# Rework of the prologue: W_in staging widened to sixteen slots on overlaid memory, casts shared between ScalarE and GpSimd, filter and bias steps reordered

A Trainium2 kernel in raw Bass for eight cores, reviewed for correctness before it was run.

## The reference

~~~python
import numpy as np
import jax
import jax.numpy as jnp
def _softmax(x, axis=-1):
    return jax.nn.softmax(x, axis=axis)
def _gelu(x):
    return jax.nn.gelu(x, approximate=True)
def _silu(x):
    return jax.nn.silu(x)
def _sigmoid(x):
    return jax.nn.sigmoid(x)
def _layernorm(x, axis=-1, eps=1e-5):
    m = jnp.mean(x, axis=axis, keepdims=True)
    v = jnp.var(x, axis=axis, keepdims=True)
    return (x - m) / jnp.sqrt(v + eps)
def _scatter_add(tgt, idx, src, axis=0):
    return tgt.at[idx].add(src)
def _segment_sum(src, seg, n):
    return jax.ops.segment_sum(src, seg, n)
kernel_name = 'mk_seq_postln_d1_jaxref_1024_2b0b7f'
def setup_inputs(seed: int = 0):
    np.random.seed(seed)
    _w = jnp.asarray
    def _L0_attn_setup():
        import jax, jax.numpy as jnp
        import numpy as np
        D_MODEL = 1024
        KERNEL_SIZE = 128
        ORDER = 2
        B, T = (4, 2048)
        def _layernorm(x, gamma, beta, eps=1e-05):
            mu = jnp.mean(x, axis=-1, keepdims=True)
            var = jnp.mean(jnp.square(x - mu), axis=-1, keepdims=True)
            return (x - mu) * jax.lax.rsqrt(var + eps) * gamma + beta
        def _fft_conv(y_bdt, kernel, T):
            K = kernel.shape[-1]
            kpad = jnp.pad(kernel, ((0, 0), (0, 0), (0, max(0, T - K))))[:, :, :T]
            n = 2 * T
            y_f = jnp.fft.rfft(y_bdt, n=n)
            k_f = jnp.fft.rfft(kpad, n=n)
            conv = jnp.fft.irfft(y_f * k_f, n=n)[:, :, :T]
            return conv
        key = jax.random.key(seed)
        ks = jax.random.split(key, 8)
        x = jax.random.normal(ks[0], (B, T, D_MODEL), dtype=jnp.float32)
        W_in = jax.random.normal(ks[1], (D_MODEL, D_MODEL * (ORDER + 1)), dtype=jnp.float32) * (1.0 / np.sqrt(D_MODEL))
        b_in = jnp.zeros((D_MODEL * (ORDER + 1),), dtype=jnp.float32)
        k0 = jax.random.normal(ks[2], (1, D_MODEL, KERNEL_SIZE), dtype=jnp.float32) * 0.02
        k1 = jax.random.normal(ks[3], (1, D_MODEL, KERNEL_SIZE), dtype=jnp.float32) * 0.02
        gamma = jnp.ones((D_MODEL,), dtype=jnp.float32)
        beta = jnp.zeros((D_MODEL,), dtype=jnp.float32)
        W_out = jax.random.normal(ks[4], (D_MODEL, D_MODEL), dtype=jnp.float32) * (1.0 / np.sqrt(D_MODEL))
        b_out = jnp.zeros((D_MODEL,), dtype=jnp.float32)
        return {'x': x, 'W_in': W_in, 'b_in': b_in, 'k0': k0, 'k1': k1, 'gamma': gamma, 'beta': beta, 'W_out': W_out, 'b_out': b_out}
    _L0_attn_in = _L0_attn_setup()
    def _L0_ffn_setup():
        import jax, jax.numpy as jnp
        import numpy as np
        EPS_NORM = 1e-08
        EPS_Q = 1e-05
        def rmsnorm(x, w):
            v = jnp.mean(jnp.square(x.astype(jnp.float32)), axis=-1, keepdims=True)
            x_hat = x * jax.lax.rsqrt(v + EPS_NORM)
            return (x_hat * w).astype(x.dtype)
        def activation_quant(x):
            scale = 127.0 / jnp.clip(jnp.max(jnp.abs(x), axis=-1, keepdims=True), EPS_Q, None)
            return jnp.clip(jnp.round(x * scale), -128, 127) / scale
        def weight_quant(w):
            scale = 1.0 / jnp.clip(jnp.mean(jnp.abs(w)), EPS_Q, None)
            return jnp.clip(jnp.round(w * scale), -1, 1) / scale
        def bitlinear(x, norm_w, w):
            x_norm = rmsnorm(x, norm_w)
            x_q = x_norm + jax.lax.stop_gradient(activation_quant(x_norm) - x_norm)
            w_q = w + jax.lax.stop_gradient(weight_quant(w) - w)
            return jnp.einsum('bsd,hd->bsh', x_q, w_q)
        key = jax.random.key(seed)
        k1, k2, k3 = jax.random.split(key, 3)
        dim, hidden = (1024, 4096)
        return {'x': jax.random.normal(k1, (4, 2048, dim), dtype=jnp.float32), 'norm1_w': jnp.ones((dim,), jnp.float32), 'w1': jax.random.normal(k2, (hidden, dim), jnp.float32) * 0.02, 'act_scale': jnp.ones((1,), jnp.float32), 'act_bias': jnp.zeros((1,), jnp.float32), 'norm2_w': jnp.ones((hidden,), jnp.float32), 'w2': jax.random.normal(k3, (dim, hidden), jnp.float32) * 0.02}
    _L0_ffn_in = _L0_ffn_setup()
    _d = {
        "L0_attn_x": _L0_attn_in["x"],
        "L0_attn_W_in": _L0_attn_in["W_in"],
        "L0_attn_b_in": _L0_attn_in["b_in"],
        "L0_attn_k0": _L0_attn_in["k0"],
        "L0_attn_k1": _L0_attn_in["k1"],
        "L0_attn_gamma": _L0_attn_in["gamma"],
        "L0_attn_beta": _L0_attn_in["beta"],
        "L0_attn_W_out": _L0_attn_in["W_out"],
        "L0_attn_b_out": _L0_attn_in["b_out"],
        "L0_ffn_norm1_w": _L0_ffn_in["norm1_w"],
        "L0_ffn_w1": _L0_ffn_in["w1"],
        "L0_ffn_act_scale": _L0_ffn_in["act_scale"],
        "L0_ffn_act_bias": _L0_ffn_in["act_bias"],
        "L0_ffn_norm2_w": _L0_ffn_in["norm2_w"],
        "L0_ffn_w2": _L0_ffn_in["w2"],
    }
    _x0 = _d["L0_attn_x"]
    _d["L0_attn_x"] = jax.random.normal(jax.random.fold_in(jax.random.key(seed), 1), (4, 4096, 1024), dtype=_x0.dtype)
    del _x0
    return _d
def reference(L0_attn_x, L0_attn_W_in, L0_attn_b_in, L0_attn_k0, L0_attn_k1, L0_attn_gamma, L0_attn_beta, L0_attn_W_out, L0_attn_b_out, L0_ffn_norm1_w, L0_ffn_w1, L0_ffn_act_scale, L0_ffn_act_bias, L0_ffn_norm2_w, L0_ffn_w2):
    def _L0_attn_ref(x, W_in, b_in, k0, k1, gamma, beta, W_out, b_out):
        import jax, jax.numpy as jnp
        import numpy as np
        D_MODEL = 1024
        KERNEL_SIZE = 128
        ORDER = 2
        B, T = (4, 2048)
        def _layernorm(x, gamma, beta, eps=1e-05):
            mu = jnp.mean(x, axis=-1, keepdims=True)
            var = jnp.mean(jnp.square(x - mu), axis=-1, keepdims=True)
            return (x - mu) * jax.lax.rsqrt(var + eps) * gamma + beta
        def _fft_conv(y_bdt, kernel, T):
            K = kernel.shape[-1]
            kpad = jnp.pad(kernel, ((0, 0), (0, 0), (0, max(0, T - K))))[:, :, :T]
            n = 2 * T
            y_f = jnp.fft.rfft(y_bdt, n=n)
            k_f = jnp.fft.rfft(kpad, n=n)
            conv = jnp.fft.irfft(y_f * k_f, n=n)[:, :, :T]
            return conv
        Bn, Tn, Dn = x.shape
        residual = x
        xn = _layernorm(x, gamma, beta)
        proj = (xn @ W_in + b_in).reshape(Bn, Tn, ORDER + 1, Dn)
        v = proj[:, :, 0, :]
        y = jnp.transpose(v, (0, 2, 1))
        for i, kern in enumerate((k0, k1)):
            xi = jnp.transpose(proj[:, :, i + 1, :], (0, 2, 1))
            y = _fft_conv(y, kern, Tn) * xi
        y = jnp.transpose(y, (0, 2, 1))
        y = y @ W_out + b_out
        return residual + y
    def _L0_ffn_ref(x, norm1_w, w1, act_scale, act_bias, norm2_w, w2):
        import jax, jax.numpy as jnp
        import numpy as np
        EPS_NORM = 1e-08
        EPS_Q = 1e-05
        def rmsnorm(x, w):
            v = jnp.mean(jnp.square(x.astype(jnp.float32)), axis=-1, keepdims=True)
            x_hat = x * jax.lax.rsqrt(v + EPS_NORM)
            return (x_hat * w).astype(x.dtype)
        def activation_quant(x):
            scale = 127.0 / jnp.clip(jnp.max(jnp.abs(x), axis=-1, keepdims=True), EPS_Q, None)
            return jnp.clip(jnp.round(x * scale), -128, 127) / scale
        def weight_quant(w):
            scale = 1.0 / jnp.clip(jnp.mean(jnp.abs(w)), EPS_Q, None)
            return jnp.clip(jnp.round(w * scale), -1, 1) / scale
        def bitlinear(x, norm_w, w):
            x_norm = rmsnorm(x, norm_w)
            x_q = x_norm + jax.lax.stop_gradient(activation_quant(x_norm) - x_norm)
            w_q = w + jax.lax.stop_gradient(weight_quant(w) - w)
            return jnp.einsum('bsd,hd->bsh', x_q, w_q)
        h = bitlinear(x, norm1_w, w1)
        h = act_scale * jnp.square(jax.nn.relu(h)) + act_bias
        y = bitlinear(h, norm2_w, w2)
        return y
    x = L0_attn_x
    x = _layernorm(x + _L0_attn_ref(x, L0_attn_W_in, L0_attn_b_in, L0_attn_k0, L0_attn_k1, L0_attn_gamma, L0_attn_beta, L0_attn_W_out, L0_attn_b_out), axis=-1)
    x = _layernorm(x + _L0_ffn_ref(x, L0_ffn_norm1_w, L0_ffn_w1, L0_ffn_act_scale, L0_ffn_act_bias, L0_ffn_norm2_w, L0_ffn_w2), axis=-1)
    return x
~~~

## The kernel before

This version passed the check below.

Parts that the change does not touch are left out, as marked.

~~~python
import numpy as np
import ml_dtypes
import concourse.bass as bass
import concourse.mybir as mybir
from concourse.bass_utils import run_bass_kernel_spmd
F32 = mybir.dt.float32
BF16 = mybir.dt.bfloat16
F16 = mybir.dt.float16
F8 = mybir.dt.float8e4
OP = mybir.AluOpType
ACT = mybir.ActivationFunctionType
AX = mybir.AxisListType.X
BFnp = ml_dtypes.bfloat16
D = 1024
OPROJ = 3072
HID = 4096
KS = 128
TILE = 128
NHALO = 2
NT = 16
NALL = NHALO + NT
NWELEM = float(HID * D)
_TRIG_NAMES = ("wf1a", "wf1b", "wf2a", "wf2b", "winv1", "nwinv1", "winv2",
               "mc", "mi", "mb")
def _phase_pair(phase_int, sgn):
    P = np.mod(phase_int, 256).astype(np.int64)
    S = np.asarray(sgn, np.float64).copy()
    quarter = (P % 64 == 0)
    v0 = np.select([P == 0, P == 64, P == 128, P == 192], [0.0, 1.0, 0.0, -1.0])
    S = np.where(quarter, S * v0, S)
    P = np.where(quarter, 64, P)
    return P.astype(np.float32), S.astype(np.float32)
def _host_consts():
    N = 256
# ... lines 35 to 37 left out
    def put(name, phase, sgn):
        P, S = _phase_pair(phase, np.broadcast_to(np.asarray(sgn, np.float64),
# ... lines 40 to 64 left out
    phi = kk * f
    sgi = np.full((KS, 128), -1.0)
    sgi[:, 0] = 0.0
    put("mi", phi, sgi)
    phb = kk * f + 64
    phb[:, 0:1] = 128 * kk + 64
    put("mb", phb, 1.0)
    c["trig_p"] = np.concatenate([c.pop("P_" + n) for n in _TRIG_NAMES], axis=1).astype(BFnp)
    c["trig_s"] = np.concatenate([c.pop("SGN_" + n) for n in _TRIG_NAMES], axis=1).astype(BFnp)
    c["ones_sq"] = np.ones((128, 128), np.float32)
    return c
NKEEP = 3
_CONST_SPECS = (("trig_p", [128, 1280], BF16), ("trig_s", [128, 1280], BF16),
                ("ones_sq", [128, 128], F32))
_ENGS = ("tensor", "vector", "scalar", "gpsimd", "sync")
_DMA_LANES = {"DS": 12, "DQ": 12}
_SEMS = (("T", "V", "S", "Q")
         + tuple(f"DS{i}" for i in range(_DMA_LANES["DS"]))
         + tuple(f"DQ{i}" for i in range(_DMA_LANES["DQ"])))
_INC = {"tensor": "T", "vector": "V", "scalar": "S", "gpsimd": "Q"}
class Sch:
    def __init__(self):
        self.ops = {e: [] for e in _ENGS}
        self.cnt = {s: 0 for s in _SEMS}
        self.lane = {"DS": 0, "DQ": 0}
    @staticmethod
    def _flat(toks):
        out = []
        def rec(d):
            if not d:
                return
            if isinstance(d, tuple) and len(d) == 2 and isinstance(d[0], str):
                out.append(d)
                return
            for x in d:
                rec(x)
        rec(tuple(toks))
        return tuple(out)
    def op(self, eng, fn, after=(), inc=True):
        sem = _INC[eng] if inc else None
        if sem:
            self.cnt[sem] += 1
        self.ops[eng].append((fn, self._flat(after), sem, 1))
        return (sem, self.cnt[sem]) if sem else None
    def dma(self, eng, out, in_, after=(), **kw):
        q = "DQ" if eng == "gpsimd" else "DS"
        sem = f"{q}{self.lane[q]}"
        self.lane[q] = (self.lane[q] + 1) % _DMA_LANES[q]
        after = self._flat(after)
        if self.cnt[sem] > 0:
            after = after + ((sem, self.cnt[sem]),)
        self.cnt[sem] += 16
        self.ops[eng].append((lambda e: e.dma_start(out=out, in_=in_, **kw), after, sem, 16))
        return (sem, self.cnt[sem])
    def everything(self):
        return tuple((s, v) for s, v in self.cnt.items() if v > 0)
    def replay(self, eng_name, e, sems):
        waited = {}
        for fn, after, sem, by in self.ops[eng_name]:
            need = {}
            for s, v in after:
# ... lines 126 to 134 left out
            if sem:
                inst.then_inc(sems[sem], by)
class Arena:
    def __init__(self, nc):
# ... lines 139 to 150 left out
def build_nc():
    nc = bass.Bass("TRN2", target_bir_lowering=False)
    dram = {}
    def din(name, shape, dtype=F32):
        dram[name] = nc.dram_tensor(name, shape, dtype, kind="ExternalInput").ap()
        return dram[name]
    x_own = din("x_own", [NT * TILE, D])
    x_halo = din("x_halo", [NHALO * TILE, D])
    hm = din("hm", [128, NHALO])
    W_in = din("W_in", [D, OPROJ])
    b_in = din("b_in", [1, OPROJ])
    kT_d = [din("k0_t", [KS, D]), din("k1_t", [KS, D])]
    gamma_t = din("gamma_t", [128, 8])
    beta_t = din("beta_t", [128, 8])
    W_out = din("W_out", [D, D])
    b_out = din("b_out", [1, D])
    nw1_r = din("nw1_r", [1, D])
    w1_t = din("w1_t", [D, HID])
# ... lines 169 to 174 left out
    out_d = nc.dram_tensor("out", [NT * TILE, D], F32, kind="ExternalOutput").ap()
    sc_xp = nc.dram_tensor("sc_xp", [NT * TILE, D], BF16, kind="Internal").ap()
    ar = Arena(nc)
    A = ar.alloc
    ones_sq = A("ones_sq", [128, 128], F32)
# ... lines 180 to 185 left out
    ln = {p: A("ln" + p, [128, 5 * NALL], F32) for p in "12"}
    xp_t = [A("xp0", [128, D], BF16)]
    stat = A("stat", [128, 8 * NT], F32)
    ch = A("ch", [128, 8 * 2 * NT], F32)
    mv3 = A("mv3", [128, 5 * NT], F32)
    bnst = A("bnst", [128, 24], F32)
    ss2 = A("ss2", [128, 4 * NT], F32)
    am2 = A("am2", [128, 4 * NT], F32)
    stg = [A(f"stg{i}", [128, 1024], F32) for i in range(2)]
    o_wq1 = ar.cur
    wq1 = A("wq1", [128, 8 * HID], F8)
    o_wq2 = ar.cur
    wq2a = A("wq2a", [128, 16 * D], F8)
    o_free = ar.cur
    Wg = [A(f"Wg{g}", [128, 8 * D], BF16) for g in range(3)]
    Wo = A("Wo", [128, 8 * D], BF16)
    o_K = ar.cur
    Ktab = [[A(f"K{k}{n}", [128, D], BF16) for n in "CIB"] for k in range(2)]
    o_beff = ar.cur
    beff = [A(f"beff{g}", [128, D], BF16) for g in range(3)]
    bo = A("bo", [128, D], BF16)
    o_xr = ar.cur
    xr = [A(f"xr{i}", [128, D], F32) for i in range(6)]
    o_xn = ar.cur
    xn = A("xn", [128, D], BF16)
    sink = A("sink", [128, D], BF16)
    xnT = [A(f"xnT{i}", [128, D], BF16) for i in range(3)]
    o_v = ar.cur
    v_b = [A(f"v{i}", [128, D], BF16) for i in range(2)]
    x1_b = A("x1b", [128, D], BF16)
    o_x2 = ar.cur
    x2_b = A("x2b", [128, D], BF16)
    o_y1 = ar.cur
    y1 = [A(f"y1_{i}", [128, D], BF16) for i in range(2)]
    y2 = A("y2", [128, D], BF16)
    y2T = A("y2T", [128, D], BF16)
    Pb = [A(f"Pb{i}", [128, D], BF16) for i in range(4)]
    xpo = A("xpo", [128, D], BF16)
    ar.cur = o_wq1
    wst = [A(f"wst{i}", [128, D], F32) for i in range(8)]
    ar.cur = o_wq2
    stg += [A(f"stg{i}", [128, 1024], F32) for i in range(2, 6)]
    ar.cur = o_free + 8 * D * 2
    tg = [A(f"tg{i}", [128, 1280], BF16) for i in range(2)]
    tg += [A(f"tg{i}", [128, 1280], F32) for i in range(2, 5)]
    ar.cur = o_x2
    trigk = A("trigk", [128, 3 * 128], F32)
    gamma_s = A("gamma_s", [128, 8], F32)
    beta_s = A("beta_s", [128, 8], F32)
    assert ar.cur <= o_x2 + D * 2
    ar.cur = o_free
    wq2b = A("wq2b", [128, 16 * D], F8)
    ar.cur = o_free + 8 * D
    t1 = [A("t1_0", [128, D], F32)]
    sqj = [A("sqj0", [128, D], BF16)]
    q16 = [A("q16_0", [128, D], F16)]
    assert ar.cur == o_free + 8 * D * 2
    t1.append(A("t1_1", [128, D], F32))
    sqj.append(A("sqj1", [128, D], BF16))
    q16 += [A(f"q16_{i}", [128, D], F16) for i in (1, 2)]
    xp_t += [A(f"xp{i}", [128, D], BF16) for i in (1, 2)]
    xq2o = [A("xq2o0", [128, D], BF16)]
    assert ar.cur == o_free + 16 * D * 2
    nw2r = A("nw2r", [128, HID], BF16)
    xq2o.append(A("xq2o1", [128, D], BF16))
    xq1T1 = A("xq1T1", [128, D], BF16)
    assert ar.cur <= o_free + 24 * D * 2
    ar.cur = o_K
    t2f = {2: A("t2f2", [128, D], F32)}
    ar.cur = o_K + 3 * D * 2
    t2f[3] = A("t2f3", [128, D], F32)
    ar.cur = o_beff
    t2f[0], t2f[1] = (A(f"t2f{i}", [128, D], F32) for i in range(2))
    ar.cur = o_xr
    stg += [A(f"stg{i}", [128, 1024], F32) for i in (6, 7)]
    r1s = [A(f"r1s{i}", [128, D], F32) for i in range(2)]
    ar.cur = o_xn
    xq1 = A("xq1", [128, D], BF16)
    nw1r = A("nw1r", [128, D], BF16)
    xq1T = [A("xq1T0", [128, D], BF16), xq1T1]
    ar.cur = o_v
    xq2T = [A(f"xq2T{i}", [128, D], BF16) for i in range(4)]
    assert ar.cur == o_y1
    out_t = A("outb", [128, D], F32)
    sch = Sch()
    op, dma = sch.op, sch.dma
    from contextlib import ExitStack
    ctx = ExitStack()
    ps = [ctx.enter_context(nc.psum_tensor(f"ps{i}", [128, 1024], F32)) for i in range(4)]
    sems = {s: ctx.enter_context(nc.semaphore("sem_" + s)) for s in _SEMS}
    free = {}
    F = free.get
    turn = [0, 1, 2, 3]
    def rot():
        i = turn.pop(0)
        turn.append(i)
        return i, F(f"ps{i}")
    def half(i, h):
        return ps[i][:, h * 512:(h + 1) * 512]
    def act(out, in_, func, after=(), **kw):
        return op("scalar", lambda e: e.activation(out, in_, func, **kw), after)
    def tt(out, a, b, o, after=()):
        return op("vector", lambda e: e.tensor_tensor(out, a, b, o), after)
    def ts(out, a, s1, s2, o0, o1=None, after=()):
        if o1 is None:
            return op("vector", lambda e: e.tensor_scalar(out, a, s1, None, o0), after)
        return op("vector", lambda e: e.tensor_scalar(out, a, s1, s2, o0, o1), after)
    def stt(out, a, s, b, o0, o1, after=()):
        return op("vector", lambda e: e.scalar_tensor_tensor(out, a, s, b, o0, o1), after)
    def table(sid, after=()):
        op("scalar", lambda e: e.add_instruction(mybir.InstLoadActFuncSet(
# ... lines 297 to 300 left out
    for _i, _funcs in enumerate(get_activation_tables(nc.m.arch).values()):
        fs = set(_funcs)
        if sin_set is None and ACT.Sin in fs:
            sin_set = _i
        if log_set is None and {ACT.Identity, ACT.Square, ACT.Relu, ACT.Abs, ACT.Sign,
                                ACT.Ln, ACT.Exp}.issubset(fs):
            log_set = _i
    MAGIC = 12582912.0
    tok_c = None
    for i, val in enumerate((1e-5, 1e-8, -MAGIC)):
        tok_c = op("vector", (lambda i, val: lambda e: e.memset(cc[:, i:i + 1], val))(i, val))
    eps5, eps8, nmagic = (cc[:, i:i + 1] for i in range(3))
    def xsrc(j):
        return x_halo[j * TILE:(j + 1) * TILE, :] if j < NHALO else \
            x_own[(j - NHALO) * TILE:(j - NHALO + 1) * TILE, :]
    tok_x, tok_ln1, tok_xn, tok_xnT, tok_xadd = {}, {}, {}, {}, {}
    tok_v, tok_x1, tok_x2, tok_y1, tok_y2, tok_y2T = {}, {}, {}, {}, {}, {}
    tok_r, tok_ln2, tok_st, out_ps = {}, {}, {}, {}
    def xload(j):
        tok_x[j] = dma("sync", xr[j % 6][:], xsrc(j), (F(f"xr{j % 6}"),))
    tok_bt = dma("sync", beta_s[:], beta_t)
    tok_gm = dma("sync", gamma_s[:], gamma_t)
    tok_tp = dma("sync", tg[0][:], dram["c_trig_p"])
    acc = (stg[0], stg[1], stg[5])
    tok_bin = []
    for g in range(3):
        z = op("vector", (lambda g: lambda e: e.memset(acc[g][:], 0.0))(g))
        tok_bin.append(dma("sync", acc[g][0:1, :], b_in[:, g * D:(g + 1) * D], (z,)))
    tok_ts = dma("sync", tg[1][:], dram["c_trig_s"])
    tok_kT = [dma("sync", stg[2 + k_][:], kT_d[k_]) for k_ in range(2)]
    xload(0)
    xload(1)
    tok_ones = dma("sync", ones_sq[:], dram["c_ones_sq"])
    tok_hm = dma("sync", hm_s[:], hm)
    tok_wst = [None] * 24
    def wst_load(p, after=()):
        g, c = divmod(p, 8)
        tok_wst[p] = dma("gpsimd", wst[p % 8][:],
                         W_in[c * 128:(c + 1) * 128, g * D:(g + 1) * D], after)
    for p in range(8):
        wst_load(p)
    _tp = 2.0 * np.pi
    _chi = float(np.float32(_tp / 256.0))
    _clo = float(np.float32(_tp / 256.0 - np.float64(_chi)))
    _thi = float(np.float32(_tp))
    _tlo = float(np.float32(_tp - np.float64(_thi)))
    tok_trig = {}
    def trig_sin():
        tP, tA, tB, tC = (tg[i][:] for i in (0, 2, 3, 4))
        k = ts(tA, tP, _chi, None, OP.mult, after=(tok_tp,))
        k = stt(tB, tP, _clo, tA, OP.mult, OP.add, (k,))
        k = ts(tA, tP, 128.5, None, OP.is_gt, after=(k,))
        k = stt(tC, tA, -_thi, tB, OP.mult, OP.add, (k,))
        k = stt(tB, tA, -_tlo, tC, OP.mult, OP.add, (k,))
        tok_trig["s"] = act(tC, tB, ACT.Sin, (k,))
        table(log_set)
    def trig_signs():
        k = tok_trig["s"]
        tok_trig["k"] = tt(trigk[:], tg[4][:, 896:1280], tg[1][:, 896:1280], OP.mult, (k, tok_ts))
        tok_trig["f"] = tt(trig[:], tg[4][:, 0:896], tg[1][:, 0:896], OP.mult)
        free["tg"] = tok_trig["f"]
    wf = {n: trig[:, i * 128:(i + 1) * 128] for i, n in enumerate(_TRIG_NAMES[:7])}
    km = [trigk[:, i * 128:(i + 1) * 128] for i in range(3)]
    def rsqrt(tmp, dst, src, n, eps, after):
        a = act(tmp, src, ACT.Ln, (after, tok_c), scale=1.0 / n, bias=eps)
        return act(dst, tmp, ACT.Exp, (a,), scale=-0.5)
    def ln_parts(pre, j, buf, dst, junk, after, dst_free=()):
        nmu, sq, lv, rs, nmr = (ln[pre][:, 5 * j + i:5 * j + i + 1] for i in range(5))
        a = act(junk[:], buf[:], ACT.Identity, after, scale=-1.0 / D, accum_out=nmu)
        if junk is sink:
            free["sink"] = a
        yield
        b = act(junk[:], buf[:], ACT.Square, (a, F("sink") if junk is sink else None), bias=nmu, accum_out=sq)
        if junk is sink:
            free["sink"] = b
        yield
        b = rsqrt(lv, rs, sq, D, eps5, b)
        b = act(nmr, nmu, ACT.Identity, (b,), scale=rs)
        yield act(dst[:], buf[:], ACT.Identity, (b, dst_free), scale=rs, bias=nmr)
    def ln1(j, between=(0, 0)):
        x, T = xr[j % 6], xnT[j % 3]
        parts = ln_parts("1", j, x, xn, sink, (tok_x[j], F("sink")), F("xn"))
        for k in between:
            next(parts)
            work(k)
        tok_xn[j] = next(parts)
        if j < NHALO:
            free[f"xr{j % 6}"] = tok_xn[j]
        tok_xnT[j] = dma("sync", T[:].rearrange("p (j r) -> p j r", j=8), xn[:],
                         (tok_xn[j], F(f"xnT{j % 3}")), transpose=True)
        free["xn"] = tok_xnT[j]
    tok_wg = [None] * 3
    tok_beff = [None] * 3
    tok_cast, tok_acc = [None] * 24, [None] * 24
    def refill(p):
        if tok_cast[p] and tok_acc[p]:
            if p + 8 < 24:
                wst_load(p + 8, (tok_cast[p], tok_acc[p]))
            else:
                jload[p - 16] = dma("gpsimd", wst[p - 16][:], w_piece(0, p - 16)[0],
                                    (tok_cast[p], tok_acc[p]))
    def cast(p):
        g, c = divmod(p, 8)
        tok_cast[p] = tok_wg[g] = act(
            Wg[g][:, c * D:(c + 1) * D], wst[p % 8][:], ACT.Identity,
            (tok_wst[p], tok_gm, F("tg") if g else None), scale=gamma_s[:, c:c + 1])
        refill(p)
    def beta_sum(p):
        g, c = divmod(p, 8)
        w = wst[p % 8]
        tok_acc[p] = stt(acc[g][:], w[:], beta_s[:, c:c + 1], acc[g][:], OP.mult, OP.add,
                         (tok_wst[p], tok_acc[p - 1] if c else (tok_bt, tok_bin[g])))
        refill(p)
    def bias(g):
        i, fr = rot()
        mm = None
        for h in range(2):
            mm = op("tensor", (lambda h: lambda e: e.matmul(
                half(i, h), ones_sq[:], acc[g][:, h * 512:(h + 1) * 512], start=True,
                stop=True))(h), (fr, tok_acc[8 * g + 7], tok_ones), inc=(h == 1))
        tok_beff[g] = act(beff[g][:], ps[i][:], ACT.Identity, (mm,))
        free[f"ps{i}"] = tok_beff[g]
        free[f"stg{(0, 1, 5)[g]}"] = mm
        if g == 2:
            free["wst"] = (tok_cast[23], tok_acc[23])
            free["x2"] = (tok_K[0], tok_K[1], tok_cast[23], tok_acc[23])
    tok_K = [None, None]
    def filter_part(k_, n):
        i, fr = rot()
        mm = None
        for h in range(2):
            mm = op("tensor", (lambda h: lambda e: e.matmul(
                half(i, h), km[n], stg[2 + k_][:, h * 512:(h + 1) * 512],
                start=True, stop=True))(h), (fr, tok_trig["k"], tok_kT[k_]), inc=(h == 1))
        tok_K[k_] = act(Ktab[k_][n][:], ps[i][:], ACT.Identity, (mm,))
        free[f"ps{i}"] = tok_K[k_]
        free[f"stg{2 + k_}"] = mm
    def project(j, g):
        i, fr = rot()
        mm = None
        for h in range(2):
            for c in range(8):
                mm = op("tensor", (lambda h, c: lambda e: e.matmul(
                    half(i, h), xnT[j % 3][:, c * 128:(c + 1) * 128],
                    Wg[g][:, c * D + h * 512:c * D + (h + 1) * 512],
                    start=(c == 0), stop=(c == 7)))(h, c),
                    (tok_xnT[j], tok_wg[g], fr) if h == 0 and c == 0 else (),
                    inc=(h == 1 and c == 7))
        if g == (2 if j >= 2 else j):
            free[f"xnT{j % 3}"] = mm
        return i, mm
    v_ps = {}
    def proj_v(j, out=True):
        v_ps[j] = project(j, 0)
        if j == NALL - 1:
# ... lines 456 to 458 left out
    def proj_v_out(j):
        i, mm = v_ps[j]
        dst = v_b[j % 2]
        t = tt(dst[:], ps[i][:], beff[0][:], OP.add, (mm, tok_beff[0], F(f"v{j % 2}")))
        free[f"ps{i}"] = t
        if j < NHALO:
            t = ts(dst[:], dst[:], hm_s[:, j:j + 1], None, OP.mult, after=(t, tok_hm))
        tok_v[j] = t
    def proj_gate(j, g):
        i, mm = project(j, g)
        dst = (x1_b, x2_b)[g - 1]
        t = tt(dst[:], ps[i][:], beff[g][:], OP.add, (mm, tok_beff[g], F(f"x{g}")))
        free[f"ps{i}"] = t
        (tok_x1, tok_x2)[g - 1][j] = t
        if j == NALL - 1:
            seam(g, mm, t)
    def conv_fwd(k_, prev, cur, tp, tc):
        banks = []
        for a, b in (("wf1a", "wf1b"), ("wf2a", "wf2b")):
            i, fr = rot()
            mm = None
            for h in range(2):
                s = slice(h * 512, (h + 1) * 512)
                op("tensor", (lambda a, i, h, s: lambda e: e.matmul(
                    half(i, h), wf[a], prev[:, s], start=True, stop=False))(a, i, h, s),
                    (fr, tp, tok_trig["f"]), inc=False)
                mm = op("tensor", (lambda b, i, h, s: lambda e: e.matmul(
                    half(i, h), wf[b], cur[:, s], start=False, stop=True))(b, i, h, s),
                    (tc,), inc=(h == 1))
            banks.append((i, mm))
        return banks
    def conv_prod(k_, banks):
        toks = []
        for n, (re, tab) in enumerate(((0, 0), (0, 1), (1, 1), (1, 2))):
            i, mm = banks[re]
            toks.append(tt(Pb[n][:], ps[i][:], Ktab[k_][tab][:], OP.mult,
                           (mm, tok_K[k_], F(f"Pb{n}"))))
            free[f"ps{i}"] = toks[-1]
        free[f"K{k_}"] = toks[-1]
        return toks
    def conv_inv(toks):
        i, fr = rot()
        mm = None
        for n, w in enumerate(("winv1", "winv2", "nwinv1", "winv2")):
            for h in range(2):
                s = slice(h * 512, (h + 1) * 512)
                mm = op("tensor", (lambda n, w, h, s: lambda e: e.matmul(
                    half(i, h), wf[w], Pb[n][:, s], start=(n == 0), stop=(n == 3),
                    skip_group_check=True))(n, w, h, s),
                    (fr, toks[n]), inc=(n == 3 and h == 1))
        for n in range(4):
            free[f"Pb{n}"] = mm
        return i, mm
    def gate1(j, i, mm):
        tok_y1[j] = tt(y1[j % 2][:], ps[i][:], x1_b[:], OP.mult,
                       (mm, tok_x1[j], F(f"y1_{j % 2}")))
        free[f"ps{i}"] = tok_y1[j]
        free["x1"] = tok_y1[j]
    def gate2(j, i, mm):
        tok_y2[j] = tt(y2[:], ps[i][:], x2_b[:], OP.mult, (mm, tok_x2[j], F("y2")))
        free[f"ps{i}"] = tok_y2[j]
        free["x2"] = tok_y2[j]
        tok_y2T[j] = dma("sync", y2T[:].rearrange("p (j r) -> p j r", j=8), y2[:],
                         (tok_y2[j], F("y2T")), transpose=True)
        free["y2"] = tok_y2T[j]
    def project_out(j):
        i, fr = rot()
        mm = None
        for h in range(2):
            for c in range(8):
                mm = op("tensor", (lambda h, c: lambda e: e.matmul(
                    half(i, h), y2T[:, c * 128:(c + 1) * 128],
                    Wo[:, c * D + h * 512:c * D + (h + 1) * 512],
                    start=(c == 0), stop=(c == 7)))(h, c),
                    (tok_y2T[j], tok_wo, fr) if h == 0 and c == 0 else (),
                    inc=(h == 1 and c == 7))
        free["y2T"] = mm
        out_ps[j] = (i, mm)
    def residual(j):
        i, mm = out_ps[j]
        b = xr[j % 6]
        tok_r[j] = stt(b[:], b[:], 2.0, ps[i][:], OP.mult, OP.add, (mm, tok_xadd[j]))
        free[f"ps{i}"] = tok_r[j]
    def w_piece(w, n):
        if w == 0:
            c, dc = divmod(n, 8)
            return (w1_t[dc * 128:(dc + 1) * 128, c * 1024:(c + 1) * 1024],
                    wq1[:, dc * HID + c * 1024:dc * HID + (c + 1) * 1024])
        return (w2_t[n * 128:(n + 1) * 128, :],
                (wq2a, wq2b)[n // 16][:, (n % 16) * D:(n % 16 + 1) * D])
    w1_order = [8 * c + dc for dc in range(8) for c in range(4)]
    w2_order = list(range(NKEEP, 32)) + list(range(NKEEP))
    jobs = [("sum", 0, n) for n in range(32)] + [("sum", 1, n) for n in w2_order[:4]]
    for n in range(28):
        jobs += [("round", 0, w1_order[n]), ("sum", 1, w2_order[4 + n])]
    jobs += [("round", 0, n) for n in w1_order[28:]]
    jobs += [("round", 1, n) for n in range(32)]
    def kept(kind, w, n):
        return n < (8, NKEEP)[w]
    last_use = {4: -6, 2: -5, 3: -4, 0: -3, 1: -2, 5: -1, 6: 100, 7: 108}
    jbuf, jnext, first = [None] * 128, [None] * 128, []
    for k_, (kind, w, n) in enumerate(jobs):
        if kept(kind, w, n) and (w == 0 or kind == "round"):
            continue
        may = [b for b in range(8) if last_use[b] < k_]
        if kind == "round" and w == 1:
            may = [b for b in may if not 2 <= b < 6 or n < 4 * (b - 2)]
        b = min(may, key=lambda b: last_use[b])
        jbuf[k_] = b
        if last_use[b] < 0 or jbuf[last_use[b]] != b and b > 5:
            first.append(k_)
        else:
            jnext[last_use[b]] = k_
        last_use[b] = k_
        if kept(kind, w, n):
            last_use[b] = jobs.index(("round", w, n))
            jbuf[last_use[b]] = b
    jload = [None] * 128
    tok_wsum = [[None] * 32, [None] * 32]
    tok_wqd = {}
    tok_scale = [None, None]
    njob = [0]
    def job_buf(k_):
        kind, w, n = jobs[k_]
        return (wst[n], "wst") if kept(kind, w, n) and w == 0 else \
            (stg[jbuf[k_]], f"stg{jbuf[k_]}")
    def job_load(k_):
        kind, w, n = jobs[k_]
        buf, name = job_buf(k_)
        jload[k_] = dma("gpsimd", buf[:], w_piece(w, n)[0], (F(name),))
    tok_u = {}
    def whole(k_):
        kind, w, n = jobs[k_]
        if kind == "round" and k_ not in tok_u:
            assert tok_scale[w] and jload[k_]
            b = job_buf(k_)[0]
            tok_u[k_] = op("gpsimd", lambda e: e.tensor_scalar(
                b[:], b[:], wq[w][:, 1:2], MAGIC, OP.mult, OP.add), (jload[k_], tok_scale[w]))
    def work(count):
        for k_ in range(njob[0], min(128, njob[0] + count)):
            kind, w, n = jobs[k_]
            b, name = job_buf(k_)
            whole(k_)
            if k_ + 1 < 128 and tok_scale[jobs[k_ + 1][1]]:
                whole(k_ + 1)
            if kind == "sum" and kept(kind, w, n):
                t = act(sink[:], b[:], ACT.Abs, (jload[k_], F("sink")),
                        accum_out=wsum[w][:, n:n + 1])
                free["sink"] = tok_wsum[w][n] = jload[jobs.index(("round", w, n))] = t
                continue
            if kind == "sum":
                t = act(b[:], b[:], ACT.Abs, (jload[k_],), accum_out=wsum[w][:, n:n + 1])
                tok_wsum[w][n] = t
            else:
                dst = w_piece(w, n)[1]
                if w == 0:
                    over = free["wst"], None if n < 8 else tok_wqd[0, n % 8]
                else:
                    over = F(f"stg{2 + n // 4}") if n < 16 else \
                        free["Wg0"] if n < 24 else free["q1_0"]
                t = act(dst, b[:], ACT.Sign, (tok_u[k_], tok_c, over), bias=nmagic,
# ... lines 620 to 638 left out
    def col(buf, n, t, i):
        return buf[:, n * t + i:n * t + i + 1]
    def round_to(dst, src, m_col, toks, h=None):
        if h is None:
            h = 1 + n16[0] % 2
# ... lines 644 to 758 left out
    def add_stats(t):
        d = Dn[t]
        i = 2 + t % 2
        a = stt(out_t[:], ps[i][:], d["k"], xp_t[t % 3][:], OP.mult, OP.add,
                (d["mm"], d["tk"], F("outb")))
        free[f"ps{i}"] = a
        free[f"xp{t % 3}"] = a
        bs = bnst[:, 12 * (t % 2):12 * (t % 2) + 12]
        for h in range(2):
            b = op("vector", (lambda h: lambda e: e.bn_stats(
                bs[:, h * 6:(h + 1) * 6], out_t[:, h * 512:(h + 1) * 512]))(h), (a,))
        b = op("vector", lambda e: e.bn_aggr(mv3[:, 5 * t:5 * t + 2], bs), (b,))
        d["mv"] = ts(mv3[:, 5 * t:5 * t + 1], mv3[:, 5 * t:5 * t + 1], -1.0, None, OP.mult,
                     after=(b,))
    def norm(t):
        nmu, var, lv, rs, nmr = (col(mv3, 5, t, i) for i in range(5))
        a = rsqrt(lv, rs, var, 1, eps5, Dn[t]["mv"])
        a = act(nmr, nmu, ACT.Identity, (a,), scale=rs)
        a = act(out_t[:], out_t[:], ACT.Identity, (a,), bias=nmr, scale=rs)
        free["outb"] = dma("sync", out_d[t * TILE:(t + 1) * TILE, :], out_t[:], (a,))
    def seam(g, mm, t):
        for b in (("t1_1", "sqj1", "q16_1", "q16_2", "xp1", "xp2", "xq2o0") if g == 1 else
                  ("xq2o1", "xq1T1")):
            free[b] = mm
        if g == 2:
            tok_nw2.append(dma("gpsimd", nw2r[:], nw2_r[0, :].partition_broadcast(128), (mm,)))
            free["t2f0"] = free["t2f1"] = (t, tok_xadd[NALL - 1])
    def ln2(j, between=(0, 0)):
        b = xr[j % 6]
        parts = ln_parts("2", j, b, xpo, xpo, (tok_r[j], F("xpo")))
        for k in between:
            next(parts)
            work(k)
        free[f"xr{j % 6}"] = t = next(parts)
        if j + 6 < NALL:
            xload(j + 6)
        tok_st[j] = dma("sync", sc_xp[(j - NHALO) * TILE:(j - NHALO + 1) * TILE, :], xpo[:], (t,))
        free["xpo"] = tok_st[j]
    def first_fwd(i):
        f1 = conv_fwd(0, v_b[(i - 1) % 2], v_b[i % 2], tok_v[i - 1], tok_v[i])
        free[f"v{(i + 1) % 2}"] = free["v"] = f1[1][1]
        return conv_prod(0, f1)
    def first_inv(i, p1):
        gate1(i, *conv_inv(p1))
    def bias_out(j):
        tok_xadd[j] = op("gpsimd", lambda e: e.tensor_tensor(
            xr[j % 6][:], xr[j % 6][:], bo[:], OP.add), (tok_xn[j], tok_boh))
    def step(i, mean=None):
        if mean is not None:
            mean_a(mean)
        proj_gate(i, 1)
        if mean is not None:
            mean_b(mean)
        f2 = conv_fwd(1, y1[(i - 2) % 2], y1[(i - 1) % 2], tok_y1[i - 2], tok_y1[i - 1])
        free[f"y1_{i % 2}"] = f2[1][1]
        p2 = conv_prod(1, f2)
        proj_gate(i - 1, 2)
        if i + 2 < NALL:
            ln1(i + 2, (1, 1))
        work(2)
        if i == NALL - 3:
            tok_nw1.append(dma("gpsimd", nw1r[:], nw1_r[0, :].partition_broadcast(128),
                               (F("sink"),)))
        if i == NALL - 2:
            xp_load(0)
            free["xq1"], free["xq1T0"] = F("xn"), F("xnT0")
        if i == NALL - 1:
            xp_load(1)
        r2 = conv_inv(p2)
        if NHALO <= i - 2:
            project_out(i - 2)
        gate2(i - 1, *r2)
# ... lines 831 to 833 left out
        if i + 1 < NALL:
            proj_v(i + 1)
        else:
            proj_gate(i, 2)
            free["r1s0"], free["r1s1"] = F("xr2"), F("xr3")
            free["t2f2"] = F("K0")
            up_mm(0, 0, rot()[0])
        if i == NALL - 2:
            ln2(i - 2)
            quant1_act(0)
            work(8)
        else:
            if NHALO <= i - 2:
                ln2(i - 2, (1, 1))
                late = {NALL - 4: 6, NALL - 3: 7}.get(i)
                if late:
                    free[f"stg{late}"] = F(f"xr{late - 6}")
                    job_load([k_ for k_ in first if jbuf[k_] == late][0])
            else:
                work(2)
            if i + 1 < NALL:
                work(2)
            else:
                quant1_act(1)
                up_act(0, 0)
                work(1)
        first_inv(i, p1)
        if i + 1 < NALL:
            bias_out(i + 1)
        if i == NALL - 2:
            quant1_dve(0)
    def last_step():
        i = NALL
        project_out(i - 2)
        f2 = conv_fwd(1, y1[(i - 2) % 2], y1[(i - 1) % 2], tok_y1[i - 2], tok_y1[i - 1])
# ... lines 869 to 884 left out
        project_out(i - 1)
        work(128)
        residual(i - 1)
        up_dve(0, 2)
        up_dve(0, 3)
    tok_nw1 = []
    def both(*ps_):
        for p in ps_:
            cast(p)
            beta_sum(p)
    table(sin_set)
    cast(0)
    cast(1)
    trig_sin()
    beta_sum(0)
    beta_sum(1)
    trig_signs()
    filter_part(0, 0)
    both(2)
    filter_part(0, 1)
    ln1(0)
    xload(2)
    both(3)
    filter_part(0, 2)
    both(4)
    filter_part(1, 0)
    ln1(1)
    xload(3)
    both(5)
    filter_part(1, 1)
    both(6)
    filter_part(1, 2)
    both(7)
    proj_v(0, False)
    proj_v(1, False)
    bias(0)
    both(8)
    proj_v_out(0)
    proj_v_out(1)
    both(9)
    ln1(2)
    xload(4)
    both(10, 11)
    p1 = first_fwd(1)
    both(12, 13)
    proj_v(2)
    ln1(3)
    for j_ in (5, 6, 7):
        xload(j_)
    both(14, 15)
    bias(1)
    proj_gate(1, 1)
    for k_ in first[:3]:
        job_load(k_)
    both(16, 17)
    first_inv(1, p1)
    proj_gate(2, 1)
    both(18, 19)
    ln1(4)
    p1 = first_fwd(2)
    both(20, 21)
    proj_v(3)
    first_inv(2, p1)
    both(22, 23)
    tok_bo = dma("gpsimd", bo[:], b_out[0, :].partition_broadcast(128))
    tok_as = dma("sync", asab[:, 0:1], as_i[0, :].partition_broadcast(128))
    tok_ab = dma("sync", asab[:, 1:2], ab_i[0, :].partition_broadcast(128))
    tok_wo = tuple(dma("gpsimd", Wo[:, c * D:(c + 1) * D], W_out[c * 128:(c + 1) * 128, :])
                   for c in range(8))
    bias(2)
    work(4)
    tok_boh = ts(bo[:], bo[:], 0.5, None, OP.mult, after=(tok_bo,))
    bias_out(2)
    bias_out(3)
    for k_ in first[3:6]:
        job_load(k_)
    done_sum = [False, False]
    last_sum = [max(k_ for k_, jb in enumerate(jobs) if jb[:2] == ("sum", w)) for w in range(2)]
    for i in range(3, NALL):
        mean = None
        for w in range(2):
            if njob[0] > last_sum[w] and not done_sum[w]:
                mean, done_sum[w] = w, True
        step(i, mean)
    last_step()
    assert njob[0] == 128 and all(done_sum)
    for c in range(2):
        free[f"xq2T{c}"] = free["v"]
    free["xq2T2"], free["xq2T3"] = free["x1"], free["x2"]
    free["outb"] = (F("y1_0"), F("y1_1"))
    for s in range(1, NT + 2):
# ... lines 976 to 1006 left out
    with nc.Block() as block:
        @block.sync
        def _(e):
            sch.replay("sync", e, sems)
            for s, v in final:
                e.wait_ge(sems[s], v)
        @block.tensor
        def _(e):
            sch.replay("tensor", e, sems)
        @block.vector
        def _(e):
            sch.replay("vector", e, sems)
        @block.scalar
        def _(e):
# ... lines 1021 to 1026 left out
def kernel(L0_attn_x, L0_attn_W_in, L0_attn_b_in, L0_attn_k0, L0_attn_k1,
# ... lines 1028 to 1031 left out
    B, T, _ = x.shape
# ... lines 1033 to 1078 left out
~~~

## The change

The prologue waits on W_in traffic and on ScalarE. The change keeps sixteen W_in pieces in flight by borrowing the space of `Wo` and of `stg2` to `stg5`, which are idle at that time. It gives the odd-numbered casts to GpSimd and moves the bias accumulators to the idle y1/y2/y2T space and `stg[0]`. As each borrowed slot drains, it is refilled with W_out, with the first staged w1 pieces or with a later W_in piece. The first four `work` jobs, the third bias and one staging load move into the first pipeline step, and two early layernorms write to `xpo` so that consecutive rows do not share `xn`.

~~~diff
--- before.py
+++ after.py
@@ -76,9 +76,9 @@
 NKEEP = 3
 _CONST_SPECS = (("trig_p", [128, 1280], BF16), ("trig_s", [128, 1280], BF16),
                 ("ones_sq", [128, 128], F32))
 _ENGS = ("tensor", "vector", "scalar", "gpsimd", "sync")
-_DMA_LANES = {"DS": 12, "DQ": 12}
+_DMA_LANES = {"DS": 12, "DQ": 16}
 _SEMS = (("T", "V", "S", "Q")
          + tuple(f"DS{i}" for i in range(_DMA_LANES["DS"]))
          + tuple(f"DQ{i}" for i in range(_DMA_LANES["DQ"])))
 _INC = {"tensor": "T", "vector": "V", "scalar": "S", "gpsimd": "Q"}
@@ -197,8 +197,9 @@
     o_wq2 = ar.cur
     wq2a = A("wq2a", [128, 16 * D], F8)
     o_free = ar.cur
     Wg = [A(f"Wg{g}", [128, 8 * D], BF16) for g in range(3)]
+    o_Wo = ar.cur
     Wo = A("Wo", [128, 8 * D], BF16)
     o_K = ar.cur
     Ktab = [[A(f"K{k}{n}", [128, D], BF16) for n in "CIB"] for k in range(2)]
     o_beff = ar.cur
@@ -224,8 +225,13 @@
     ar.cur = o_wq1
     wst = [A(f"wst{i}", [128, D], F32) for i in range(8)]
     ar.cur = o_wq2
     stg += [A(f"stg{i}", [128, 1024], F32) for i in range(2, 6)]
+    ar.cur = o_Wo
+    wst += [A(f"wst{i}", [128, D], F32) for i in range(8, 12)]
+    wst += stg[2:]
+    ar.cur = o_y1
+    acc = [A(f"acc{i}", [128, D], F32) for i in range(2)] + [stg[0]]
     ar.cur = o_free + 8 * D * 2
     tg = [A(f"tg{i}", [128, 1280], BF16) for i in range(2)]
     tg += [A(f"tg{i}", [128, 1280], F32) for i in range(2, 5)]
     ar.cur = o_x2
@@ -317,28 +323,29 @@
     tok_v, tok_x1, tok_x2, tok_y1, tok_y2, tok_y2T = {}, {}, {}, {}, {}, {}
     tok_r, tok_ln2, tok_st, out_ps = {}, {}, {}, {}
     def xload(j):
         tok_x[j] = dma("sync", xr[j % 6][:], xsrc(j), (F(f"xr{j % 6}"),))
+    tok_tp = dma("sync", tg[0][:], dram["c_trig_p"])
     tok_bt = dma("sync", beta_s[:], beta_t)
     tok_gm = dma("sync", gamma_s[:], gamma_t)
-    tok_tp = dma("sync", tg[0][:], dram["c_trig_p"])
-    acc = (stg[0], stg[1], stg[5])
-    tok_bin = []
-    for g in range(3):
-        z = op("vector", (lambda g: lambda e: e.memset(acc[g][:], 0.0))(g))
-        tok_bin.append(dma("sync", acc[g][0:1, :], b_in[:, g * D:(g + 1) * D], (z,)))
+    tok_bin = [None] * 3
+    def bias_row(g):
+        z = op("vector", lambda e: e.memset(acc[g][:], 0.0), (F("stg0") if g == 2 else None,))
+        tok_bin[g] = dma("sync", acc[g][0:1, :], b_in[:, g * D:(g + 1) * D], (z,))
+    bias_row(0)
+    bias_row(1)
     tok_ts = dma("sync", tg[1][:], dram["c_trig_s"])
-    tok_kT = [dma("sync", stg[2 + k_][:], kT_d[k_]) for k_ in range(2)]
     xload(0)
     xload(1)
+    tok_kT = [dma("sync", stg[k_][:], kT_d[k_]) for k_ in range(2)]
     tok_ones = dma("sync", ones_sq[:], dram["c_ones_sq"])
     tok_hm = dma("sync", hm_s[:], hm)
     tok_wst = [None] * 24
     def wst_load(p, after=()):
         g, c = divmod(p, 8)
-        tok_wst[p] = dma("gpsimd", wst[p % 8][:],
+        tok_wst[p] = dma("gpsimd", wst[p % 16][:],
                          W_in[c * 128:(c + 1) * 128, g * D:(g + 1) * D], after)
-    for p in range(8):
+    for p in range(16):
         wst_load(p)
     _tp = 2.0 * np.pi
     _chi = float(np.float32(_tp / 256.0))
     _clo = float(np.float32(_tp / 256.0 - np.float64(_chi)))
@@ -378,37 +385,52 @@
         b = act(nmr, nmu, ACT.Identity, (b,), scale=rs)
         yield act(dst[:], buf[:], ACT.Identity, (b, dst_free), scale=rs, bias=nmr)
     def ln1(j, between=(0, 0)):
         x, T = xr[j % 6], xnT[j % 3]
-        parts = ln_parts("1", j, x, xn, sink, (tok_x[j], F("sink")), F("xn"))
+        n, name = (xpo, "xpo") if j in (1, 3) else (xn, "xn")
+        parts = ln_parts("1", j, x, n, sink, (tok_x[j], F("sink")), F(name))
         for k in between:
             next(parts)
             work(k)
         tok_xn[j] = next(parts)
         if j < NHALO:
             free[f"xr{j % 6}"] = tok_xn[j]
-        tok_xnT[j] = dma("sync", T[:].rearrange("p (j r) -> p j r", j=8), xn[:],
+        tok_xnT[j] = dma("sync", T[:].rearrange("p (j r) -> p j r", j=8), n[:],
                          (tok_xn[j], F(f"xnT{j % 3}")), transpose=True)
-        free["xn"] = tok_xnT[j]
-    tok_wg = [None] * 3
+        free[name] = tok_xnT[j]
+    tok_wg = [(), (), ()]
     tok_beff = [None] * 3
     tok_cast, tok_acc = [None] * 24, [None] * 24
+    tok_wo = []
     def refill(p):
-        if tok_cast[p] and tok_acc[p]:
-            if p + 8 < 24:
-                wst_load(p + 8, (tok_cast[p], tok_acc[p]))
-            else:
-                jload[p - 16] = dma("gpsimd", wst[p - 16][:], w_piece(0, p - 16)[0],
-                                    (tok_cast[p], tok_acc[p]))
+        both_ = (tok_cast[p], tok_acc[p])
+        if not all(both_):
+            return
+        if p < 8:
+            wst_load(p + 16, both_)
+        elif p < 12:
+            for c in (2 * (p - 8), 2 * (p - 8) + 1):
+                tok_wo.append(dma("gpsimd", Wo[:, c * D:(c + 1) * D],
+                                  W_out[c * 128:(c + 1) * 128, :], both_))
+        elif p < 16:
+            free[f"stg{p - 10}"] = both_
+            job_load(first[p - 12])
+        else:
+            jload[p - 16] = dma("gpsimd", wst[p - 16][:], w_piece(0, p - 16)[0], both_)
     def cast(p):
         g, c = divmod(p, 8)
-        tok_cast[p] = tok_wg[g] = act(
-            Wg[g][:, c * D:(c + 1) * D], wst[p % 8][:], ACT.Identity,
-            (tok_wst[p], tok_gm, F("tg") if g else None), scale=gamma_s[:, c:c + 1])
+        dst, src, by = Wg[g][:, c * D:(c + 1) * D], wst[p % 16][:], gamma_s[:, c:c + 1]
+        after = (tok_wst[p], tok_gm, F("tg") if g else None)
+        if p % 2:
+            tok_cast[p] = op("gpsimd", lambda e: e.tensor_scalar(dst, src, by, None, OP.mult),
+                             after)
+        else:
+            tok_cast[p] = act(dst, src, ACT.Identity, after, scale=by)
+        tok_wg[g] += (tok_cast[p],)
         refill(p)
     def beta_sum(p):
         g, c = divmod(p, 8)
-        w = wst[p % 8]
+        w = wst[p % 16]
         tok_acc[p] = stt(acc[g][:], w[:], beta_s[:, c:c + 1], acc[g][:], OP.mult, OP.add,
                          (tok_wst[p], tok_acc[p - 1] if c else (tok_bt, tok_bin[g])))
         refill(p)
     def bias(g):
@@ -419,23 +441,27 @@
                 half(i, h), ones_sq[:], acc[g][:, h * 512:(h + 1) * 512], start=True,
                 stop=True))(h), (fr, tok_acc[8 * g + 7], tok_ones), inc=(h == 1))
         tok_beff[g] = act(beff[g][:], ps[i][:], ACT.Identity, (mm,))
         free[f"ps{i}"] = tok_beff[g]
-        free[f"stg{(0, 1, 5)[g]}"] = mm
-        if g == 2:
-            free["wst"] = (tok_cast[23], tok_acc[23])
-            free["x2"] = (tok_K[0], tok_K[1], tok_cast[23], tok_acc[23])
+        if g == 0:
+            free["y1_0"] = free["y1_1"] = mm
+        elif g == 1:
+            free["y2"] = free["y2T"] = mm
+        else:
+            free["stg0"] = mm
+            free["wst"] = (tok_cast[16:24], tok_acc[23])
+            free["x2"] = (tok_K[0], tok_K[1], tok_cast[16:24], tok_acc[23])
     tok_K = [None, None]
     def filter_part(k_, n):
         i, fr = rot()
         mm = None
         for h in range(2):
             mm = op("tensor", (lambda h: lambda e: e.matmul(
-                half(i, h), km[n], stg[2 + k_][:, h * 512:(h + 1) * 512],
+                half(i, h), km[n], stg[k_][:, h * 512:(h + 1) * 512],
                 start=True, stop=True))(h), (fr, tok_trig["k"], tok_kT[k_]), inc=(h == 1))
         tok_K[k_] = act(Ktab[k_][n][:], ps[i][:], ACT.Identity, (mm,))
         free[f"ps{i}"] = tok_K[k_]
-        free[f"stg{2 + k_}"] = mm
+        free[f"stg{k_}"] = mm
     def project(j, g):
         i, fr = rot()
         mm = None
         for h in range(2):
@@ -554,9 +580,9 @@
     jobs += [("round", 0, n) for n in w1_order[28:]]
     jobs += [("round", 1, n) for n in range(32)]
     def kept(kind, w, n):
         return n < (8, NKEEP)[w]
-    last_use = {4: -6, 2: -5, 3: -4, 0: -3, 1: -2, 5: -1, 6: 100, 7: 108}
+    last_use = {2: -6, 3: -5, 4: -4, 5: -3, 1: -2, 0: -1, 6: 100, 7: 108}
     jbuf, jnext, first = [None] * 128, [None] * 128, []
     for k_, (kind, w, n) in enumerate(jobs):
         if kept(kind, w, n) and (w == 0 or kind == "round"):
             continue
@@ -811,8 +837,11 @@
             mean_b(mean)
         f2 = conv_fwd(1, y1[(i - 2) % 2], y1[(i - 1) % 2], tok_y1[i - 2], tok_y1[i - 1])
         free[f"y1_{i % 2}"] = f2[1][1]
         p2 = conv_prod(1, f2)
+        if i == 3:
+            bias(2)
+            job_load(first[5])
         proj_gate(i - 1, 2)
         if i + 2 < NALL:
             ln1(i + 2, (1, 1))
         work(2)
@@ -849,9 +878,9 @@
                 if late:
                     free[f"stg{late}"] = F(f"xr{late - 6}")
                     job_load([k_ for k_ in first if jbuf[k_] == late][0])
             else:
-                work(2)
+                work(6)
             if i + 1 < NALL:
                 work(2)
             else:
                 quant1_act(1)
@@ -896,47 +925,45 @@
     cast(0)
     cast(1)
     trig_sin()
     beta_sum(0)
+    trig_signs()
     beta_sum(1)
-    trig_signs()
-    filter_part(0, 0)
-    both(2)
-    filter_part(0, 1)
+    both(2, 3)
     ln1(0)
     xload(2)
-    both(3)
-    filter_part(0, 2)
-    both(4)
-    filter_part(1, 0)
+    both(4, 5)
     ln1(1)
     xload(3)
-    both(5)
-    filter_part(1, 1)
-    both(6)
-    filter_part(1, 2)
-    both(7)
+    filter_part(0, 0)
+    both(6, 7)
+    filter_part(0, 1)
+    filter_part(0, 2)
+    bias_row(2)
+    both(8, 9)
+    ln1(2)
+    xload(4)
+    tok_bo = dma("gpsimd", bo[:], b_out[0, :].partition_broadcast(128))
+    both(10, 11)
     proj_v(0, False)
     proj_v(1, False)
+    both(12)
     bias(0)
-    both(8)
+    filter_part(1, 0)
     proj_v_out(0)
     proj_v_out(1)
-    both(9)
-    ln1(2)
-    xload(4)
-    both(10, 11)
+    filter_part(1, 1)
+    filter_part(1, 2)
     p1 = first_fwd(1)
-    both(12, 13)
-    proj_v(2)
+    both(13, 14)
     ln1(3)
     for j_ in (5, 6, 7):
         xload(j_)
-    both(14, 15)
+    both(15)
+    job_load(first[4])
+    proj_v(2)
     bias(1)
     proj_gate(1, 1)
-    for k_ in first[:3]:
-        job_load(k_)
     both(16, 17)
     first_inv(1, p1)
     proj_gate(2, 1)
     both(18, 19)
@@ -945,20 +972,14 @@
     both(20, 21)
     proj_v(3)
     first_inv(2, p1)
     both(22, 23)
-    tok_bo = dma("gpsimd", bo[:], b_out[0, :].partition_broadcast(128))
     tok_as = dma("sync", asab[:, 0:1], as_i[0, :].partition_broadcast(128))
     tok_ab = dma("sync", asab[:, 1:2], ab_i[0, :].partition_broadcast(128))
-    tok_wo = tuple(dma("gpsimd", Wo[:, c * D:(c + 1) * D], W_out[c * 128:(c + 1) * 128, :])
-                   for c in range(8))
-    bias(2)
-    work(4)
-    tok_boh = ts(bo[:], bo[:], 0.5, None, OP.mult, after=(tok_bo,))
+    tok_boh = op("gpsimd", lambda e: e.tensor_scalar(bo[:], bo[:], 0.5, None, OP.mult),
+                 (tok_bo,))
     bias_out(2)
     bias_out(3)
-    for k_ in first[3:6]:
-        job_load(k_)
     done_sum = [False, False]
     last_sum = [max(k_ for k_, jb in enumerate(jobs) if jb[:2] == ("sum", w)) for w in range(2)]
     for i in range(3, NALL):
         mean = None
~~~

## The check

The check is the build for the chip, then a run in the instruction-level simulator with its race detector on. The run must end, and the outputs must be finite and agree with the reference within bounds. The ways it can end:

A. it passes
B. a data race: two accesses to the same memory (SBUF, PSUM or DRAM) that nothing orders, a PSUM bank conflict among them
C. a semaphore race: a wait that different increments can meet, or an increment or clear that is not ordered with a wait and can change what the wait sees
D. deadlock or hang: instructions wait on each other for ever, whether the build finds the cycle, the simulator stops, or the run times out
E. NaN or inf turns up in an output or on the way
F. wrong values: finite, but they differ from the reference by more than the check allows
G. a read of memory that was never written or still holds another tile's data, or an access out of bounds
H. the build refuses the kernel: no space, an operand or instruction that the hardware rules do not allow, or a check of the builder such as low-precision accumulation
I. the chip stops the program with an error

## The review, before the run

**Deadlock.** Every token names an operation already recorded, and each engine replays in recording order. That order is therefore a valid schedule. The sixteen DQ lanes chain on their own count (`after + ((sem, self.cnt[sem]),)`), so no wait can be met by another DMA's increments. The total is 32 semaphores.

**Borrowed W_in slots.** `wst8..11` are 4 × 4096 B, exactly `Wo`. Slot 8 covers W_out chunks 0 and 1, matching `2 * (p - 8)`. `wst += stg[2:]` runs while `stg` has six entries, so slots 12..15 are `stg2..5`, matching `free[f"stg{p - 10}"]`. Every refill waits on both readers, `both_ = (tok_cast[p], tok_acc[p])`. It fires once, because `cast` finds no `tok_acc` yet.

**Casts on two engines.** One last token no longer covers a weight group, and `tok_wg[g] += (tok_cast[p],)` collects all eight. `project` reads it only after the group is complete: `proj_v(0)` after piece 11, `proj_gate(1,1)` after 15, gate 2 after 23. `free["x2"]` and `free["wst"]` take `tok_cast[16:24]`, so the last S and Q casts are both waited for; `_flat` walks lists. Group 1 and 2 casts wait on `F("tg")`, a VectorE token that follows the Sin. The GpSimd casts touch SBUF only. The Trainium skill's GPSIMD reference says consecutive Pool instructions are no barrier between its cores. The bo halving passes `tok_boh` to `bias_out`, so that dependence has a semaphore.

**Accumulators.** `acc0` covers y1_0/y1_1 and `acc1` covers y2/y2T; 8192 B ends at Pb0. `bias(0)` and `bias(1)` set those frees before the first `gate1` and `gate2`. `acc[2]` is `stg[0]`: `bias_row(2)` waits on the last k0 filter matmul, and the load of `first[5]` follows the matmul in `bias(2)`.

**PSUM rotation.**
- Filter 0 takes ps0, ps1, ps2; the held `proj_v` results take ps3 and ps0; `bias(0)` takes ps1; `filter_part(1,0)` takes ps2.
- Both `proj_v_out` calls then free ps3 and ps0 before `filter_part(1,1)` and `(1,2)` take them.
- `first_fwd(1)` takes ps1 and ps2, both freed.
- In step 3, `bias(2)` gets ps3, freed by `gate1(2)`. The total is still 30 turns after step 3, so fixed-bank code later is unaffected.

**Staging map, the place of least trust.** The new `last_use` gives `first[0..5]` = jobs 8..13 on buffers 2, 3, 4, 5, 1, 0, which fits the refill code. Job 87 is position 72 of a six-cycle, so kept w2 piece 0 lands in `stg2`, piece 1 in `stg4`, piece 2 in `stg1`.
- `round(1,0)` therefore writes the first 1024 B of its own source. The w1 kept pieces already do this in `wst`.
- Pieces 1..3 then write the rest of `stg2` behind `F("stg2")`. The line that updates it is not shown, but reloading a kept buffer already needed that update in the old map.
- The w2 `round` jobs never reuse `stg2`. `stg3` ends at job 94, `stg4` at 101 (n=5), `stg5` at 104 (n=8), all before those areas are overwritten.
- Buffers 6 and 7 still start late, at jobs 105 and 112, after their loads in steps 14 and 15.

**Job count.** Before: 4 + 8 = 12 after step 3. Now: 1+1+2+6+2 = 12. `work(6)` sits in the branch only i=3 takes with that meaning, so the scale steps stay aligned. Job 13's load precedes its use in step 4.

**Other reuse.** `xpo` carries rows 1 and 3 under `F("xpo")`, and the first `ln2` waits on the row 3 transpose. xnT0 is freed by `proj_v(0)` before `ln1(3)`, xnT1 by `proj_gate(1,1)` before `ln1(4)`. v0 is freed by `first_fwd(1)` before `proj_v(2)`.

**Numerics and legality.** The cast is still fp32 times gamma rounded to bf16. `tensor_scalar` with a pointer scalar already runs on GpSimd. The overlays add no footprint.

Chances: A 86%, B 6%, C 1%, D 1%, E 1%, F 2%, G 1%, H 2%, I 0%.
Forecast: A.

## The result

The version passed the check. It also gave the right result on a Trainium2 chip.

## Why

The run shows that the version passes and that a Trainium2 chip gives the right result. No run with a part left out is shown, so the reasons below come from the code. The slips named were not run.

**Weight groups cast by two engines.** Odd pieces now run on GpSimd and even ones on ScalarE, so no single count counts every cast of a group. `tok_wg[g] += (tok_cast[p],)` collects all eight tokens, and `project` puts them on its first matmul. By then the group is complete: `proj_v(0, False)` follows piece 11, `proj_gate(1, 1)` follows piece 15, and group 2 is first used in step 3, after piece 23. Had the old assignment of the last token stayed, pieces 7, 15 and 23 would each have named only GpSimd. The weight token would then have named no ScalarE count. The order after the even casts would have rested on the refill DMAs, which wait for those casts and stand ahead of the last odd cast in the GpSimd queue.

**Sixteen staging slots.** `wst8` to `wst11` take 16384 bytes, the size of `Wo`, and `wst += stg[2:]` adds `stg2` to `stg5`. A slot is refilled only after both of its readers: `both_ = (tok_cast[p], tok_acc[p])`. The index arithmetic agrees: piece p and piece p + 16 share a slot, slot 8 + n holds W_out chunks 2n and 2n + 1, and `p - 10` maps pieces 12 to 15 to `stg2` to `stg5`. The new `last_use` makes `first[0]` to `first[3]` choose those same buffers. With the old order of buffers, `first[0]` would have been a load into `stg4` while piece 12 had released only `stg2`.

**Accumulators on borrowed space.** `acc[0]` lies over `y1_0` and `y1_1`, `acc[1]` over `y2` and `y2T`. `free["y1_0"] = free["y1_1"] = mm` comes from the matmuls that read `acc[0]`, and it is set before `first_inv(1, p1)` is recorded. `bias(1)` does the same for `y2` and `y2T` before step 3. `acc[2]` is `stg[0]`, and `bias_row(2)` waits on `F("stg0")`, which by then is the matmul of `filter_part(0, 2)`.

**`bias(2)` inside step 3.** It stands before `proj_gate(i - 1, 2)`, the first writer of `x2_b`, whose space holds `trigk`, `gamma_s` and `beta_s`. It sets both `tok_beff[2]` and `free["x2"]`. Placed after that call, that first write would have been recorded with neither token.

**PSUM held over other work.** The two early projections hold ps3 and ps0. `bias(0)` and `filter_part(1, 0)` take ps1 and ps2, and both `proj_v_out` calls precede `filter_part(1, 1)`, which takes ps3. One more `rot()` before them would have handed out ps3 with no free token, since nothing had used ps3 before, while VectorE had yet to read it.

**Job count.** Step 3 used to follow `work(4)` and do eight jobs. It now does 1 + 1 + 2 + 6 + 2 = 12, so later steps start at the same job.

**In-place rounding.** Counting the cycle puts kept w2 piece 0 in `stg2`, so its rounding writes the first 1024 bytes of its own source. The earlier version, which passed, rounds kept w1 pieces with the same geometry in `wst`.

The evidence does not settle how the release of `stg2` is recorded after that rounding, because those lines are left out. Nor does it show which of these edges the run would have missed if absent.

## On a chip

A simulator pass leaves open faults that only real timing brings out. The Trainium skill's DMA page says that transposes in flight from two descriptor streams can silently corrupt each other, and the transposes printed here all go through `sync`. The chip run gave the right result, but no repeated runs are shown.

## The review in hindsight

The review was right, and so was its reason. The step that decided it was treating each moved buffer as three questions: byte extent, last reader, and the line that carries the token. It answered them for `wst8` to `wst15`, the two accumulators and `stg[0]`.

Two counts also closed real suspicions. The PSUM rotation was followed buffer by buffer across the held `proj_v` results. The work count 1+1+2+6+2 = 12 was compared with the old 4 + 8.

It also noticed that one last token no longer names the casts of both engines, and checked `tok_wg`, `free["x2"]` and `free["wst"]` for that. It did not mention that the refill waits in the GpSimd queue also put the even casts before the last odd one. The staging map was named as the least trusted place. Its one open line, the update of `stg2` after a kept piece, was stated as not shown and argued from the old map. No real flaw stands out.

## What to carry to other kernels

When work that ran on one in-order engine is split over two, look for every place that kept only the last token of a group; each must now be ordered after the work of both engines. When a buffer is laid over idle memory, compare the byte extents, then find the line that hands the tokens of its last readers, on every engine that reads it, to the memory's next user, and check that this line is recorded before that user. When steps are reordered around a rotating set of PSUM buffers or a job counter, recount both with numbers.
